# A change to a kernel

A Trainium2 kernel in raw Bass. Each change is traced through the code before it is run; then its result is given, and at the end why.

## The inputs

The reference program's inputs, by name, type and shape:

~~~text
x: float32 [6250, 96]
src: int32 [200000]
dst: int32 [200000]
edge_attr_32: float32 [200000, 32]
L0_gnn_W1: float32 [96, 96]
L0_gnn_b1: float32 [96]
L0_gnn_W2: float32 [96, 96]
L0_gnn_b2: float32 [96]
L0_gnn_ln_in_w: float32 [96]
L0_gnn_ln_in_b: float32 [96]
L0_gnn_ln_out_w: float32 [96]
L0_gnn_ln_out_b: float32 [96]
L1_gnn_W1: float32 [96, 96]
L1_gnn_b1: float32 [96]
L1_gnn_W2: float32 [96, 96]
L1_gnn_b2: float32 [96]
L1_gnn_gamma: float32 [96]
L1_gnn_beta: float32 [96]
L1_gnn_eps: float32 [1]
L2_gnn_W0: float32 [96, 96]
L2_gnn_b0: float32 [96]
L2_gnn_g0: float32 [96]
L2_gnn_be0: float32 [96]
L2_gnn_W1: float32 [96, 96]
L2_gnn_b1: float32 [96]
L2_gnn_g1: float32 [96]
L2_gnn_be1: float32 [96]
L3_gnn_W1_msg: float32 [96, 96]
L3_gnn_W1_edge: float32 [32, 96]
L3_gnn_W1_root: float32 [96, 96]
L3_gnn_b1: float32 [96]
L3_gnn_W2_msg: float32 [96, 96]
L3_gnn_W2_edge: float32 [32, 96]
L3_gnn_W2_root: float32 [96, 96]
L3_gnn_b2: float32 [96]
~~~

## The kernel

This version passes the check below. Parts that the changes do not touch are left out, as marked.

~~~python
from contextlib import ExitStack
import concourse.bass as bass
from concourse import mybir
P = 128
N = 6250
E = 200000
D = 96
DE = 32
NT = (N + P - 1) // P
GT = 4
NG = (NT + GT - 1) // GT
TT = NG * GT
TAIL = N - (NT - 1) * P
QUAD = 4 * P
CH = 16
HALF = CH * P
BODIES = (E + 2 * HALF - 1) // (2 * HALF)
HALVES = 2 * BODIES
EP = HALVES * HALF
# ... lines 20 to 23 left out
W = 8
WPT = P // W
WINDOWS = NT * WPT
READ = 3
KEYW = 512
BLOCK = 32
BLOCKS = HALF // BLOCK
PAIR = 2
POOL_LOADS = 4
# ... lines 33 to 39 stand in the diff
AX = mybir.AxisListType
F32 = mybir.dt.float32
BF16 = mybir.dt.bfloat16
F16 = mybir.dt.float16
I32 = mybir.dt.int32
# ... lines 45 to 51 left out
KINDS = [SUM, SUM, SUM, SUM, SUM, MAX, MAX]
def gnn_program(nc, a, out):
    with ExitStack() as ctx:
        def sb(name, shape, dt=F32):
            return ctx.enter_context(nc.sbuf_tensor(name, shape, dt))
        def ps(name, shape, dt=F32):
            return ctx.enter_context(nc.psum_tensor(name, shape, dt))
        def sem(name):
            return ctx.enter_context(nc.semaphore(name))
        table_d = nc.dram_tensor("table_scratch", (NT * P, D), F32, kind="Internal").ap()
        scan_d = nc.dram_tensor("scan_scratch", (EP, D), F32, kind="Internal").ap()
# ... lines 63 to 69 stand in the diff
        V = sb("V", [P, TT, D])
        Z = sb("Z", [P, TT, D])
        rows = sb("rows", [P, len(ROWS), D])
        mats = sb("mats", [D, len(MATS), D])
        emats = sb("emats", [DE, 2, D])
        gin_eps = sb("gin_eps", [P, 1])
# ... lines 76 to 80 left out
        ident = sb("ident", [P, P])
        upper = sb("upper", [P, P])
        ones = sb("ones", [P, P])
        real_row = sb("real_row", [P, 1])
        zero_b = sb("zero_b", [P, P], BF16)
        count = sb("count", [P, TT])
# ... lines 87 to 89 left out
        dinv = sb("dinv", [P, TT])
        last_row = sb("last_row", [P, TT], U32)
        last_a = sb("last_a", [P, TT], I32)
        last_b = sb("last_b", [P, TT], I32)
        mean = sb("mean", [P, TT])
        rstd = sb("rstd", [P, TT])
# ... lines 96 to 110 stand in the diff
        used = [0]
        def carve(parts, shape, dt=F32):
# ... lines 113 to 119 stand in the diff
                piece = piece.bitcast(dt)
# ... lines 121 to 128 stand in the diff
        ea = carve(DE, [2, HALF])
        ring = carve(P, [SLOTS * 4, D])
        scan = carve(D, [2, QUAD])
        stored = carve(P, [2, CH, D])
# ... lines 133 to 163 stand in the diff
        hi_f = U[:, :, :].rearrange("p t d -> p (t d)")[:, HALVES * CH:2 * HALVES * CH]
        cur_i = V[:, :, :].rearrange("p t d -> p (t d)").bitcast(I32)[0:HALVES, 0:HALF]
        prev_i = V[:, :, :].rearrange("p t d -> p (t d)").bitcast(I32)[0:HALVES, HALF:2 * HALF]
# ... lines 167 to 169 left out
        psT = ps("psT", [P, QUAD])
        psM = ps("psM", [P, QUAD])
        psX = ps("psX", [P, QUAD])
# ... lines 173 to 187 left out
        s_v = sem("vector_chain")
# ... lines 189 to 191 left out
        s_from_pe = sem("tensor_to_vector")
        s_src = sem("src_loaded")
        s_keys = sem("edge_keys_made")
# ... lines 195 to 204 stand in the diff
        s_deg = sem("degrees_done")
        s_hotw = sem("window_one_hots_made")
        s_win = sem("window_counts_done")
# ... lines 208 to 215 stand in the diff
        class EdgeSems:
            def __init__(self, kind):
                self.tbl = sem(f"{kind}_table_ready")
                self.tblw = sem(f"{kind}_table_written")
                self.idx = [sem(f"{kind}_idx_landed_{h}") for h in range(2)]
                self.keep = [sem(f"{kind}_keep_landed_{h}") for h in range(2)]
                self.ea = [sem(f"{kind}_edge_attr_landed_{h}") for h in range(2)]
                self.g = [sem(f"{kind}_gathered_{s}") for s in range(SLOTS)]
# ... lines 224 to 237 left out
        s_lo = sem("linear_product_copied")
        s_outr = sem("output_ready")
        s_out = sem("output_stored")
        def node(t):
            return t[:, 0:NT, :]
# ... lines 243 to 246 left out
        def row(name):
            return rows[:, ROWS.index(name), :]
# ... lines 249 to 253 left out
        NODE_HALVES = [(0, SPLIT), (SPLIT, NT)]
# ... lines 255 to 271 left out
        def _(sp):
# ... lines 273 to 288 left out
            sp.dma_start(gin_eps[:, :], a["L1_gnn_eps"].partition_broadcast(P)).then_inc(s_param, 16)
# ... lines 290 to 292 left out
            sp.wait_ge(s_keys, 1)
            sp.dma_start(keys_d.rearrange("(h e) k -> h (e k)", e=HALF), edge_keys.rearrange("p e k -> p (e k)")
# ... lines 295 to 302 stand in the diff
                    sp.sem_inc(s_turn, 1)
                    for j in range(POOL_LOADS, WPT):
                        load_window(sp, d, buf, j, s_kl)
# ... lines 306 to 315 stand in the diff
                    for r in range(RING):
                        d = sp.snap(i * RING + r)
                        sp.wait_ge(s_dag, i * RING + (NT * k + r + 1))
                        sp.sem_inc(s_turn, 1)
                        sp.dma_start(adj[:, r, :, :].rearrange("p t c -> p (t c)"), adj_tile(d)
                                     ).then_inc(s_at[r], 16)
                sp.wait_ge(s_dag, NT * k + NT)
                sp.dma_start(adj[:, 0, :, :].rearrange("p t c -> p (t c)"), adj_tile(NT - 1)
                             ).then_inc(s_at[0], 16)
            def conv_loads(k):
                kind = KINDS[k]
                s_, n = conv_sems(k)
                base = 8 * BODIES * n
# ... lines 329 to 331 left out
                with sp.Fori(0, BODIES) as it:
                    for h in range(2):
                        half = sp.snap(it * 2 + h)
                        sp.wait_ge(s_.fwd, it * 8 + (base + 4 * h + 4))
                        sp.wait_ge(s_.scan, it * 8 + (base + 4 * h + 4))
                        sp.sem_inc(s_turn, 1)
                        sp.dma_start(idx[:, h, :], a["src_chunks"][bass.ds(half, 1), :, :].rearrange("a p c -> p (a c)")
                                     ).then_inc(s_.idx[h], 16)
                        sp.dma_start(keep[:, h, :], flag_d[kind][bass.ds(half, 1), :].rearrange("a e -> (a e)")
                                     .partition_broadcast(D)).then_inc(s_.keep[h], 16)
# ... lines 342 to 348 stand in the diff
                for k in range(5):
                    conv_loads(k)
# ... lines 351 to 358 left out
        def _(pool):
            nc.gpsimd.iota(iota_i[:, :], pattern=[[1, P]], base=0, channel_multiplier=0).then_inc(s_iota, 1)
            nc.gpsimd.iota(part_i[:, :], pattern=[[0, 1]], base=0, channel_multiplier=1).then_inc(s_iota, 1)
            nc.gpsimd.iota(window_i, pattern=[[1, WINDOWS]], base=0, channel_multiplier=0).then_inc(s_iota, 1)
            nc.gpsimd.iota(window_key_i, pattern=[[KEYW, WINDOWS]], base=0, channel_multiplier=0).then_inc(s_iota, 1)
# ... lines 364 to 371 stand in the diff
                for j in range(POOL_LOADS):
                    load_window(pool, d, buf, j, s_pkl)
            def relative_keys(d, buf, turn):
                pool.wait_ge(s_kl[buf], turn * (16 * (WPT - POOL_LOADS)) + 16 * (WPT - POOL_LOADS))
                pool.wait_ge(s_pkl[buf], turn * (16 * POOL_LOADS) + 16 * POOL_LOADS)
                pool.wait_ge(s_hotw, d * WPT + WPT)
                pool.sem_inc(s_turn, 1)
                own_window = window_key[:, bass.ds(d * WPT, WPT)].unsqueeze(2).to_broadcast([P, WPT, READ])
# ... lines 380 to 387 stand in the diff
                    relative_keys(i * 2, 0, i)
# ... lines 389 to 396 stand in the diff
                with pool.Fori(0, BODIES) as it:
                    for h in range(2):
                        pool.wait_ge(s_.idx[h], it * 16 + (16 * BODIES * n + 16))
                        pool.wait_ge(s_.fwd, it * 8 + (8 * BODIES * n + 4 * h + 4))
                        pool.sem_inc(s_turn, 1)
# ... lines 402 to 407 left out
                pool.wait_ge(s_.st[1], 16 * (BODIES * (n + 1) + 1))
                for t in range(NT):
# ... lines 410 to 416 stand in the diff
                gathers(k)
        @block.tensor
        def _(pe):
            for s_ in edge_sems:
                pe.sem_inc(s_.fwd, 8)
                pe.sem_inc(s_.back, 2)
            pe.sem_inc(s_win, 4)
            pe.sem_inc(s_deg, 2)
            pe.sem_inc(s_lateru, 2)
            pe.sem_inc(s_dag, RING)
            pe.sem_inc(s_hotu, 2)
            pe.sem_inc(s_lt, 2)
            pe.sem_inc(s_lm, 2)
            pe.wait_ge(s_const, 1)
            half_w = WINDOWS // 2
            def count_blocks(c, b, start, stop):
# ... lines 433 to 439 stand in the diff
            count_blocks(0, 0, True, False)
            with pe.Fori(0, BLOCKS // 2 - 1) as i:
# ... lines 442 to 454 stand in the diff
                    for j in range(WPT):
                        pe.wait_ge(s_hotw, d * WPT + (j + 2 * WPT + 1))
                        pe.wait_ge(s_wev, d * WPT + (j + 1))
                        for c in range(READ):
                            last = nc.tensor.matmul(banks[j % 4][:, 0:NT * W],
# ... lines 460 to 462 left out
                        last.then_inc(s_win, 1)
                        if j == WPT // 2 and before is not None:
                            degrees(before, 1 - buf)
                count_windows(0, 0)
                with pe.Fori(0, NT // 2) as i:
# ... lines 468 to 475 stand in the diff
                with pe.Fori(0, BODIES) as it:
                    for h in range(2):
                        pe.wait_ge(s_hot, it * 2 + (h + 1))
                        for c in range(CH):
                            last = nc.tensor.matmul(hist, hot_lo[:, h, c, :], hot_hi[:, h, c, :], start=False,
# ... lines 481 to 497 stand in the diff
                    for t in range(NT):
                        last = nc.tensor.matmul(psF[r % 2][:, 0:PARTS * D], adj[:, r, t, :],
                                                parts[:, t, :, :].rearrange("p s d -> p (s d)"),
                                                start=(t == 0), stop=(t == NT - 1))
                    last.then_inc(s_dag, 1)
                full = NT // RING
                with pe.Fori(0, full) as i:
                    for r in range(RING):
                        tile(i, r, i * 16 + 16 * ((full + (r == 0)) * k + 1))
                tile(full, 0, 16 * (full + 1) * (k + 1))
            def linear(j):
                src, w, dst = LIN[j]
                base = NG * j
                def turn(g, b):
                    pe.wait_ge(s_stage, g + (base + 1))
                    pe.wait_ge(s_yt, g + (base + 1))
                    for t in range(GT):
                        last = nc.tensor.transpose(psF[b][0:D, t * P:(t + 1) * P], stage[:, b, t, :], ident[:, :])
# ... lines 516 to 531 left out
            def conv(k):
                s_, n = conv_sems(k)
                base = 8 * BODIES * n
                def feature_major(it, s):
# ... lines 536 to 542 left out
                    for c in range(4):
# ... lines 544 to 547 left out
                        else:
                            last = nc.tensor.transpose(psF[b][0:D, c * P:(c + 1) * P], rows_in, ident[:, :])
                    last.then_inc(s_.fwd, 1)
                def edge_major(it, s):
# ... lines 552 to 554 left out
                    for c in range(4):
                        last = nc.tensor.transpose(psB[b][:, c * D:(c + 1) * D], scan[:, b, c * P:(c + 1) * P],
# ... lines 557 to 565 left out
            for what, n in STEPS:
                if what == "lin":
                    linear(n)
# ... lines 569 to 575 stand in the diff
                if (what, n) == ("lin", 3):
                    for i in range(2):
# ... lines 578 to 581 left out
        def _(act):
# ... lines 583 to 598 left out
            def linear(j):
                src, w, dst = LIN[j]
                base = NG * j
                act.wait_ge(s_lin, j + 1)
                def stage_group(g, b):
                    act.wait_ge(s_lt, g + (base + 1))
                    nc.scalar.copy(stage[:, b, :, :], src[:, bass.ds(g * GT, GT), :]).then_inc(s_stage, 1)
                def copy_turned(g, b):
                    act.wait_ge(s_lt, g + (base + 3))
                    act.wait_ge(s_lm, g + (base + 1))
                    nc.scalar.copy(yT[:, b, :], psF[b][0:D, :]).then_inc(s_yt, 1)
                stage_group(0, 0)
                with act.Fori(0, NG // 2) as i:
                    stage_group(i * 2 + 1, 1)
                    copy_turned(i * 2, 0)
                    stage_group(i * 2 + 2, 0)
                    copy_turned(i * 2 + 1, 1)
# ... lines 616 to 629 stand in the diff
                    act.wait_ge(s_deg, d + 1)
                    for j in range(WPT):
                        act.wait_ge(s_win, d * WPT + (j + 5))
                        nc.scalar.copy(built[:, buf, :, j * W:(j + 1) * W],
                                       banks[j % 4][:, 0:NT * W].rearrange("p (t w) -> p t w", w=W)).then_inc(s_wev, 1)
                    act.wait_ge(s_wev, d * WPT + (WPT + 4))
                    act.dma_start(adj_tile(d), built[:, buf, :, :].rearrange("p t c -> p (t c)")
                                  ).then_inc(s_ast[buf], 16)
                tile_pairs(act, collect)
            def conv(k):
                s_, n = conv_sems(k)
                base = 8 * BODIES * n
                with act.Fori(0, BODIES) as it:
                    for s in range(SLOTS):
                        h, q, b = s // 4, s % 4, s % 2
                        if q == 0:
                            act.wait_ge(s_.st[h], it * 16 + (16 * BODIES * n + 16))
                        act.wait_ge(s_.back, it * 8 + (base + s + 3))
                        nc.scalar.copy(stored[:, h, q * 4:(q + 1) * 4, :],
                                       psB[b][:, 0:4 * D].rearrange("p (c d) -> p c d", d=D)).then_inc(s_.evac, 1)
                        if q == 3:
                            act.wait_ge(s_.evac, it * 8 + (base + s + 3))
                            act.dma_start(
# ... lines 653 to 667 stand in the diff
            square_and_root(H)
            square_and_root(U)
# ... lines 670 to 695 left out
        def _(dve):
            chained, handed, to_pe = [0], [0], [0]
            V_ = nc.vector
            def link(ins):
                chained[0] += 1
                ins.then_inc(s_v, 1)
                dve.wait_ge(s_v, chained[0])
# ... lines 703 to 710 left out
            for s_ in edge_sems:
                dve.sem_inc(s_.scan, 8)
            dve.sem_inc(s_hotw, 2 * WPT)
            dve.sem_inc(s_dev, 2)
# ... lines 715 to 721 stand in the diff
            V_.tensor_copy(window_key, window_key_i)
            V_.tensor_copy(iota_f[:, :], iota_i[:, :])
# ... lines 724 to 727 left out
            V_.tensor_scalar(real_row[:, :], part_f[:, :], float(TAIL), None, ALU.is_lt).then_inc(s_const, 1)
            dve.wait_ge(s_prev, 48)
# ... lines 730 to 741 stand in the diff
            link(V_.tensor_scalar(key_t, src_i, P - 1, None, ALU.bitwise_and))
            V_.tensor_copy(edge_keys[:, :, 1], key_t).then_inc(s_keys, 1)
# ... lines 744 to 755 left out
            dve.wait_ge(s_lateru, BLOCKS + 2)
            half_w = WINDOWS // 2
            for bank in range(2):
                part = slice(bank * half_w, (bank + 1) * half_w)
                link(V_.tensor_copy(read_blocks[:, part], psF[bank][0:1, 0:half_w]))
                V_.tensor_scalar(first_edge[:, part], read_blocks[:, part], float(BLOCK), float(EP - READ * P),
# ... lines 762 to 781 stand in the diff
                            e = j * READ + c
                            last = V_.tensor_scalar(hot_key[:, j % 4, c, :], place_h, own_key[:, buf, e:e + 1], None,
                                                    ALU.is_equal)
                        last.then_inc(s_hotw, 1)
                tile_pairs(dve, one_hots)
# ... lines 787 to 800 stand in the diff
                link(V_.memset(hot_hi, 0.0))
                dve.wait_ge(s_dst, 16)
                link(V_.tensor_scalar(lo_i, dst_i, P - 1, None, ALU.bitwise_and))
                link(V_.tensor_copy(lo_f, lo_i))
                link(V_.tensor_scalar(lo_i, dst_i, 7, None, ALU.logical_shift_right))
                link(V_.tensor_copy(hi_f, lo_i))
                with dve.Fori(0, BODIES) as it:
                    for h in range(2):
                        dve.wait_ge(s_hotu, it * 2 + (h + 1))
                        for c in range(CH):
                            e = it * (2 * CH) + (h * CH + c)
                            V_.tensor_scalar(hot_lo[:, h, c, :], iota_b[:, :], lo_f[:, bass.ds(e, 1)], None,
                                             ALU.is_equal)
                            last = V_.tensor_scalar(hot_hi[:, h, c, 0:TT], iota_b[:, 0:TT], hi_f[:, bass.ds(e, 1)],
                                                    None, ALU.is_equal)
# ... lines 816 to 838 stand in the diff
            scalar_turn()
            V_.reciprocal(dinv[:, 0:NT], dinv[:, 0:NT])
# ... lines 841 to 855 left out
            def layernorm(dst, src, w=None, b=None, relu=False):
# ... lines 857 to 866 left out
                else:
                    link(V_.tensor_tensor(node(dst), node(dst), per_node(rstd), ALU.mult))
# ... lines 869 to 875 stand in the diff
                def group(g, b):
                    dve.wait_ge(s_lm, g + (base + 3))
                    to = dst[:, bass.ds(g * GT, GT), :]
                    product = psB[b][:, 0:GT * D].rearrange("p (t d) -> p t d", d=D)
                    if scaled:
                        factor = dinv[:, bass.ds(g * GT, GT)].unsqueeze(2).to_broadcast([P, GT, D])
# ... lines 882 to 911 stand in the diff
                    link(V_.memset(scan[:, :, :], 0.0))
                base = 8 * BODIES * n
                op0, op1 = (ALU.add, ALU.max) if KINDS[k] == MAX else (ALU.mult, ALU.add)
                dve.sem_inc(s_.tbl, 1)
                if meanwhile is not None:
                    meanwhile()
                with dve.Fori(0, BODIES) as it:
                    for s in range(SLOTS):
                        h, q, b = s // 4, s % 4, s % 2
                        if q == 0:
                            dve.wait_ge(s_.keep[h], it * 16 + (16 * BODIES * n + 16))
                        dve.wait_ge(s_.fwd, it * 8 + (base + s + 9))
                        dve.wait_ge(s_.back, it * 8 + (base + s + 1))
                        dve.wait_ge(s_.scan, it * 8 + (base + s + 8))
                        V_.tensor_tensor_scan(scan[:, b, :], keep[:, h, q * QUAD:(q + 1) * QUAD], psF[b][0:D, :],
# ... lines 927 to 940 stand in the diff
                link(V_.tensor_tensor(node(t), node(t), per_node(dinv), ALU.mult))
            def add(dst, x, y):
                link(V_.tensor_tensor(node(dst), node(x), node(y), ALU.add))
# ... lines 944 to 954 stand in the diff
            link(V_.tensor_scalar(node(U), node(U), 0.0, None, ALU.max))
            gcn(1, 1, "L0_gnn_b2")
# ... lines 957 to 965 stand in the diff
            linear(3)
            add_row(V, "L1_gnn_b2")
            def clear_tail(t):
                link(V_.tensor_scalar(t[:, NT - 1, :], t[:, NT - 1, :], real_row[:, 0:1], None, ALU.mult))
            def feature_sums(t, i):
                link(V_.tensor_reduce(bn_a[:, :], node(t).rearrange("p t d -> p d t"), AX.X, ALU.add))
                dve.sem_inc(s_to_pe, 1)
# ... lines 973 to 1026 left out
~~~

## The check

Each version is built for the chip and then run in the instruction-level simulator with its race detector on. The run must end, and the outputs must be finite and agree with the reference within bounds. A version can fail by a data race, a semaphore race, a deadlock, NaN or inf, wrong values, a read of memory that it has not written, or a refusal by the build. The simulator fills memory that was never written with NaN and refuses most reads of bytes that still belong to an earlier tile. The race detector takes semaphore waits and drains, with what follows from them, as order. Queue order serves between TensorE's matmuls and transposes, except in the row-tile case below; on another engine it does not order a compute instruction's write after an earlier compute instruction's read, whatever the distance. It also counts as data races, when nothing orders them, two engines on one PSUM bank and 32-partition quadrant, reads included; two matmuls from different row tiles of one tiling mode into one bank and quadrant; and two Pool instructions in which different Q7 cores both read or both write the same 16 partitions, the cores being counted from each operand's start partition. A wait on an engine's compute instruction covers its earlier compute instructions. Most reads of SBUF or PSUM bytes last written under another tensor's name are refused, padding included.

## Change 1, to the kernel above

~~~diff
--- before.py
+++ after.py
@@ -33,7 +33,9 @@
 ABLK = NT * P
 SPLIT = (NT + 1) // 2
 RING = 4
-PARTS = 3
+PARTS = 2
+TOP = 14
+LEAST_EXPONENT = 20
 assert NT * W <= KEYW and NT % 2 == 1 and READ * P % BLOCK == 0 and NT % RING == 1 and NG % 2 == 1
 ALU = mybir.AluOpType
 ACT = mybir.ActivationFunctionType
@@ -63,7 +65,7 @@
         flag_d = [nc.dram_tensor(f"flag_scratch_{n}", (HALVES, HALF), BF16, kind="Internal").ap()
                   for n in ("sum", "max")]
         keys_d = nc.dram_tensor("edge_keys_scratch", (EP, 2), F32, kind="Internal").ap()
-        adj_d = nc.dram_tensor("adjacency_scratch", (NT * P, ABLK), BF16, kind="Internal").ap()
+        adj_d = nc.dram_tensor("adjacency_scratch", (NT * P, ABLK), F16, kind="Internal").ap()
         X = sb("X", [P, TT, D])
         H = sb("H", [P, TT, D])
         U = sb("U", [P, TT, D])
@@ -96,15 +98,20 @@
         bn_a = sb("bn_a", [P, D])
         bn_b = sb("bn_b", [P, D])
         bn_c = sb("bn_c", [P, D])
-        ones_b = sb("ones_b", [P, 1], BF16)
+        ones_h = sb("ones_h", [P, 1], F16)
         first_edge = sb("first_edge", [1, WINDOWS], I32)
         read_blocks = sb("read_blocks", [1, WINDOWS])
-        windows_f = sb("windows_f", [1, 1])
-        windows_i = sb("windows_i", [1, 1], I32)
-        real_count = sb("real_count", [P, TT])
-        most = sb("most", [P, 1])
         regular_f = sb("regular_f", [1, 1])
         regular_i = sb("regular_i", [1, 1], I32)
+        peaks = sb("peaks", [P, NG])
+        peak = sb("peak", [P, 1])
+        top = sb("top", [1, 1])
+        exponent = sb("exponent", [1, 1])
+        exponent_i = sb("exponent_i", [1, 1], I32)
+        powers = sb("powers", [1, 2])
+        powers_f = sb("powers_f", [1, 2])
+        powers_i = sb("powers_i", [1, 2], I32)
+        scales = sb("scales", [P, 2])
         stage = sb("stage", [P, 2, GT, D])
         yT = sb("yT", [D, 2, GT * P])
         region = sb("region", [P, (RING * ABLK + NT * PARTS * D) // 2])
@@ -113,7 +120,7 @@
             size = 1
             for n in shape:
                 size *= n
-            words = size // (2 if dt == BF16 else 1)
+            words = size // (2 if dt in (BF16, F16) else 1)
             piece = region[0:parts, used[0]:used[0] + words]
             used[0] += words
             if dt != F32:
@@ -121,8 +128,8 @@
             names = "abcd"[:len(shape)]
             return piece.rearrange(f"p ({' '.join(names)}) -> p {' '.join(names)}",
                                    **{n: v for n, v in zip(names[1:], shape[1:])})
-        adj = carve(P, [RING, NT, P], BF16)
-        parts = carve(P, [NT, PARTS, D], BF16)
+        adj = carve(P, [RING, NT, P], F16)
+        parts = carve(P, [NT, PARTS, D], F16)
         used[0] = 0
         idx = carve(P, [2, CH], U32)
         keep = carve(D, [2, HALF], BF16)
@@ -133,31 +140,31 @@
         used[0] = 0
         hot_lo = carve(P, [2, CH, P], BF16)
         hot_hi = carve(P, [2, CH, 64], BF16)
+        used[0] = 0
+        built = carve(P, [2, NT, P], F16)
+        hot_src = carve(P, [4, P, PAIR * READ], F16)
+        hot_key = carve(P, [4, READ, NT * W], F16)
+        keys = carve(P, [2, WPT * READ, 2])
+        own_key = carve(P, [2, WPT * READ])
+        place_h16 = carve(P, [2, WPT * READ], F16)
+        build_end = used[0]
+        window_h = carve(P, [WINDOWS], F16)
+        window_key = carve(P, [WINDOWS])
+        window_i = carve(P, [WINDOWS], I32)
+        window_key_i = carve(P, [WINDOWS], I32)
+        place_rep = carve(P, [P, PAIR * READ], F16)
+        place_rep_i = carve(P, [P, PAIR * READ], I32)
+        later = carve(HALVES, [2, 2, WINDOWS], F16)
+        end_i = carve(HALVES, [2, BLOCKS], I32)
+        end_f = carve(HALVES, [2, BLOCKS])
+        place_h = window_h[:, 0:NT * W]
+        used[0] = 0
         same = carve(HALVES, [HALF], BF16)
         newseg = carve(HALVES, [HALF], BF16)
         src_i = carve(HALVES, [HALF], I32)
         key_i = carve(HALVES, [HALF], I32)
         key_t = carve(HALVES, [HALF], I32)
-        used[0] += 1024
-        set_up_end = used[0]
-        window_h = carve(P, [WINDOWS], BF16).bitcast(F16)
-        window_key = carve(P, [WINDOWS])
-        window_i = carve(P, [WINDOWS], I32)
-        window_key_i = carve(P, [WINDOWS], I32)
-        place_rep = carve(P, [P, PAIR * READ], BF16)
-        place_rep_i = carve(P, [P, PAIR * READ], I32)
-        later = carve(HALVES, [2, 2, WINDOWS], BF16)
-        end_i = carve(HALVES, [2, BLOCKS], I32)
-        end_f = carve(HALVES, [2, BLOCKS])
-        place_h = window_h[:, 0:NT * W]
-        used[0] = 0
-        built = carve(P, [2, NT, P], BF16)
-        hot_src = carve(P, [4, P, PAIR * READ], BF16)
-        hot_key = carve(P, [4, READ, NT * W], BF16)
-        keys = carve(P, [2, WPT * READ, 2])
-        own_key = carve(P, [2, WPT * READ])
-        place_b = carve(P, [2, WPT * READ], BF16)
-        assert used[0] <= set_up_end
+        assert used[0] <= build_end
         dst_i = H[:, :, :].rearrange("p t d -> p (t d)").bitcast(I32)[:, 0:HALVES * CH]
         lo_i = H[:, :, :].rearrange("p t d -> p (t d)").bitcast(I32)[:, HALVES * CH:2 * HALVES * CH]
         lo_f = U[:, :, :].rearrange("p t d -> p (t d)")[:, 0:HALVES * CH]
@@ -195,10 +202,10 @@
         s_keysw = sem("edge_keys_written")
         s_later = sem("block_ends_compared")
         s_lateru = sem("block_ends_counted")
-        s_windows = sem("window_reads_decided")
-        s_most = sem("most_edges_made")
-        s_mostt = sem("most_edges_turned")
-        s_mode = sem("mode_decided")
+        s_regular = sem("path_decided")
+        s_peak = sem("peak_or_powers_made")
+        s_peakt = sem("peak_turned_or_powers_spread")
+        s_tail = sem("sums_taken_on")
         s_kl = [sem(f"keys_landed_{b}") for b in range(2)]
         s_pkl = [sem(f"keys_landed_by_pool_{b}") for b in range(2)]
         s_prep = sem("window_keys_made_relative")
@@ -208,8 +215,9 @@
         s_wev = sem("window_counts_copied")
         s_ast = [sem(f"adjacency_stored_{h}") for h in range(2)]
         s_at = [sem(f"adjacency_landed_{r}") for r in range(RING)]
-        s_left = sem("table_or_remainder_ready")
-        s_cut = sem("part_rounded")
+        s_scales = sem("table_and_scales_ready")
+        s_cut = sem("first_part_rounded")
+        s_rest = sem("second_part_rounded")
         s_dag = sem("product_done")
         s_dev = sem("product_summed")
         s_turn = sem("turns")
@@ -295,8 +303,8 @@
                          ).then_inc(s_keysw, 16)
             sp.wait_ge(s_flagw, 32)
             sp.wait_ge(s_keysw, 16)
-            sp.wait_ge(s_windows, 1)
-            windows_fit = sp.value_load(windows_i[0:1, 0:1], min_val=0, max_val=1)
+            sp.wait_ge(s_regular, 1)
+            regular = sp.value_load(regular_i[0:1, 0:1], min_val=0, max_val=1)
             def build_loads():
                 def load_windows(d, buf, turn):
                     sp.wait_ge(s_prep, d + 1)
@@ -306,10 +314,8 @@
                 tile_pairs(sp, load_windows)
                 sp.wait_ge(s_ast[0], 16 * (NT // 2 + 2))
                 sp.wait_ge(s_ast[1], 16 * (NT // 2 + 1))
-            with sp.If(windows_fit == 1):
+            with sp.If(regular == 1):
                 build_loads()
-            sp.wait_ge(s_mode, 1)
-            mode = sp.value_load(regular_i[0:1, 0:1], min_val=0, max_val=1)
             def product_loads(k):
                 sp.wait_ge(s_dag, NT * k + RING)
                 with sp.Fori(0, NT // RING) as i:
@@ -342,7 +348,7 @@
                         if kind == MAX:
                             sp.dma_start(ea[:, h, :], a["edge_attr_halves"][bass.ds(half, 1), :, :].rearrange(
                                 "a f e -> f (a e)")).then_inc(s_.ea[h], 16)
-            with sp.If(mode == 1):
+            with sp.If(regular == 1):
                 for k in range(5):
                     product_loads(k)
             with sp.Else():
@@ -364,8 +370,8 @@
             nc.gpsimd.iota(place_rep_i, pattern=[[1, P], [0, PAIR * READ]], base=0, channel_multiplier=0
                            ).then_inc(s_iota, 1)
             pool.sem_inc(s_prep, 2)
-            pool.wait_ge(s_windows, 1)
-            windows_fit = pool.value_load(windows_i[0:1, 0:1], min_val=0, max_val=1)
+            pool.wait_ge(s_regular, 1)
+            regular = pool.value_load(regular_i[0:1, 0:1], min_val=0, max_val=1)
             def load_windows(d, buf):
                 pool.wait_ge(s_prep, d + 1)
                 pool.sem_inc(s_turn, 1)
@@ -380,8 +386,8 @@
                 nc.gpsimd.tensor_tensor(own_key[:, buf, :].rearrange("p (j c) -> p j c", c=READ),
                                         keys[:, buf, :, 0].rearrange("p (j c) -> p j c", c=READ),
                                         own_window, ALU.subtract)
-                nc.gpsimd.tensor_copy(place_b[:, buf, :], keys[:, buf, :, 1]).then_inc(s_prep, 1)
-            with pool.If(windows_fit == 1):
+                nc.gpsimd.tensor_copy(place_h16[:, buf, :], keys[:, buf, :, 1]).then_inc(s_prep, 1)
+            with pool.If(regular == 1):
                 load_windows(0, 0)
                 with pool.Fori(0, NT // 2) as i:
                     load_windows(i * 2 + 1, 1)
@@ -389,8 +395,6 @@
                     load_windows(i * 2 + 2, 0)
                     relative_keys(i * 2 + 1, 1, i)
                 relative_keys(NT - 1, 0, NT // 2)
-            pool.wait_ge(s_mode, 1)
-            mode = pool.value_load(regular_i[0:1, 0:1], min_val=0, max_val=1)
             def gathers(k):
                 s_, n = conv_sems(k)
                 pool.wait_ge(s_.tblw, 16 * (n + 1))
@@ -410,7 +414,7 @@
                     nc.gpsimd.indirect_dma_start(
                         Z[:, t, :], None, scan_d, bass.IndirectOffsetOnAxis(ap=last_row[:, t:t + 1], axis=0)
                     ).then_inc(s_.agg, 16)
-            with pool.If(mode == 0):
+            with pool.If(regular == 0):
                 for k in range(5):
                     gathers(k)
             for k in (5, 6):
@@ -433,7 +437,7 @@
                 pe.wait_ge(s_later, c + 1)
                 for end, of_end in enumerate((psF, psB)):
                     for bank in range(2):
-                        last = nc.tensor.matmul(of_end[bank][0:1, 0:half_w], ones_b[0:HALVES, :],
+                        last = nc.tensor.matmul(of_end[bank][0:1, 0:half_w], ones_h[0:HALVES, :],
                                                 later[:, b, end, bank * half_w:(bank + 1) * half_w],
                                                 start=start, stop=stop)
                 last.then_inc(s_lateru, 1)
@@ -442,13 +446,13 @@
                 count_blocks(i * 2 + 1, 1, False, False)
                 count_blocks(i * 2 + 2, 0, False, False)
             count_blocks(BLOCKS - 1, 1, False, True)
-            pe.wait_ge(s_windows, 1)
-            windows_fit = pe.value_load(windows_i[0:1, 0:1], min_val=0, max_val=1)
+            pe.wait_ge(s_regular, 1)
+            regular = pe.value_load(regular_i[0:1, 0:1], min_val=0, max_val=1)
             def build():
                 def degrees(d, buf):
                     pe.wait_ge(s_wev, d * WPT + (WPT + 4))
                     for t in range(NT):
-                        last = nc.tensor.matmul(psX[:, bass.ds(d, 1)], built[:, buf, t, :], ones_b[:, :],
+                        last = nc.tensor.matmul(psX[:, bass.ds(d, 1)], built[:, buf, t, :], ones_h[:, :],
                                                 start=(t == 0), stop=(t == NT - 1))
                     last.then_inc(s_deg, 1)
                 def count_windows(d, buf, before=None):
@@ -468,8 +472,6 @@
                     count_windows(i * 2 + 1, 1, i * 2)
                     count_windows(i * 2 + 2, 0, i * 2 + 1)
                 degrees(NT - 1, 0)
-                pe.wait_ge(s_most, 1)
-                nc.tensor.transpose(psT[0:1, 0:P], most[:, :], ident[:, :]).then_inc(s_mostt, 1)
             def histogram():
                 hist = psX[:, 0:64]
                 nc.tensor.matmul(hist, zero_b[:, :], zero_b[:, 0:64], start=True, stop=False)
@@ -481,17 +483,19 @@
                                                     stop=False)
                         last.then_inc(s_hotu, 1)
                 nc.tensor.matmul(hist, zero_b[:, :], zero_b[:, 0:64], start=False, stop=True).then_inc(s_hist, 1)
-            with pe.If(windows_fit == 1):
+            with pe.If(regular == 1):
                 build()
-            pe.wait_ge(s_mode, 1)
-            mode = pe.value_load(regular_i[0:1, 0:1], min_val=0, max_val=1)
-            with pe.If(mode == 0):
+            with pe.If(regular == 0):
                 histogram()
             pe.wait_ge(s_cnt, 1)
             nc.tensor.matmul(psT[:, 0:TT], upper[:, :], count[:, :], start=True, stop=True)
             nc.tensor.matmul(psM[:, 0:TT], ones[:, :], count[:, :], start=True, stop=True).then_inc(s_pre, 1)
             def product(k):
-                pe.wait_ge(s_cut, 6 * (k + 1))
+                pe.wait_ge(s_peak, 2 * k + 1)
+                nc.tensor.transpose(psT[0:1, 0:P], peak[:, :], ident[:, :]).then_inc(s_peakt, 1)
+                pe.wait_ge(s_peak, 2 * k + 2)
+                nc.tensor.matmul(psM[:, 0:2], ones[0:1, :], powers[:, :], start=True, stop=True).then_inc(s_peakt, 1)
+                pe.wait_ge(s_rest, 2 * (k + 1))
                 def tile(i, r, landed):
                     pe.wait_ge(s_at[r], landed)
                     pe.wait_ge(s_dev, i * RING + (NT * k + r + 1))
@@ -569,7 +573,7 @@
                 elif KINDS[n] == MAX:
                     conv(n)
                 else:
-                    with pe.If(mode == 1):
+                    with pe.If(regular == 1):
                         product(n)
                     with pe.Else():
                         conv(n)
@@ -616,14 +620,10 @@
                 copy_turned(NG - 1, 0)
             def cut(k):
                 table = H if k == 2 else V
-                for part in range(PARTS):
-                    for half, (t0, t1) in enumerate(NODE_HALVES):
-                        if (part, half) == (0, 0):
-                            act.wait_ge(s_left, 5 * k + 1)
-                        elif part > 0:
-                            act.wait_ge(s_left, 5 * k + 2 * part + half)
-                        of = table if part == 0 else Z
-                        nc.scalar.copy(parts[:, t0:t1, part, :], of[:, t0:t1, :]).then_inc(s_cut, 1)
+                act.wait_ge(s_scales, k + 1)
+                for t0, t1 in NODE_HALVES:
+                    nc.scalar.activation(parts[:, t0:t1, 0, :], table[:, t0:t1, :], ACT.Copy, scale=scales[:, 0:1]
+                                         ).then_inc(s_cut, 1)
             def build():
                 def collect(d, buf, turn):
                     act.wait_ge(s_ast[buf], turn * 16 + 16)
@@ -653,15 +653,13 @@
                                 scan_d.rearrange("(i p c) d -> i p (c d)", p=P, c=CH)[bass.ds(it * 2 + h, 1), :, :]
                                 .rearrange("a p m -> p (a m)"),
                                 stored[:, h, :, :].rearrange("p c d -> p (c d)")).then_inc(s_.st[h], 16)
-            act.wait_ge(s_windows, 1)
-            windows_fit = act.value_load(windows_i[0:1, 0:1], min_val=0, max_val=1)
-            with act.If(windows_fit == 1):
+            act.wait_ge(s_regular, 1)
+            regular = act.value_load(regular_i[0:1, 0:1], min_val=0, max_val=1)
+            with act.If(regular == 1):
                 build()
-            act.wait_ge(s_mode, 1)
-            mode = act.value_load(regular_i[0:1, 0:1], min_val=0, max_val=1)
             from_vector(lambda: nc.scalar.activation(dinv[:, 0:NT], dinv[:, 0:NT], ACT.Sqrt))
             def sums(k):
-                with act.If(mode == 1):
+                with act.If(regular == 1):
                     cut(k)
                 with act.Else():
                     conv(k)
@@ -715,7 +713,7 @@
             dve.sem_inc(s_lo, 2)
             V_.memset(zero_b[:, :], 0.0)
             V_.memset(ones[:, :], 1.0)
-            V_.memset(ones_b[:, :], 1.0)
+            V_.memset(ones_h[:, :], 1.0)
             dve.wait_ge(s_iota, 5)
             V_.tensor_copy(window_h, window_i)
             V_.tensor_copy(place_rep, place_rep_i)
@@ -730,12 +728,12 @@
             link(V_.tensor_tensor(same, cur_i, prev_i, ALU.is_equal))
             V_.tensor_scalar(newseg, same, -NEG, NEG, ALU.mult, ALU.add).then_inc(s_flag, 1)
             dve.wait_ge(s_src, 16)
-            window_bits, key_bits, place_bits = W.bit_length() - 1, KEYW.bit_length() - 1, 7
+            window_bits, key_bits, place_h16its = W.bit_length() - 1, KEYW.bit_length() - 1, 7
             link(V_.tensor_scalar(key_i, cur_i, window_bits, key_bits, ALU.logical_shift_right,
                                   ALU.logical_shift_left))
             link(V_.tensor_scalar(key_t, cur_i, W - 1, None, ALU.bitwise_and))
             link(V_.tensor_tensor(key_i, key_i, key_t, ALU.bitwise_or))
-            link(V_.tensor_scalar(key_t, src_i, place_bits, window_bits, ALU.logical_shift_right,
+            link(V_.tensor_scalar(key_t, src_i, place_h16its, window_bits, ALU.logical_shift_right,
                                   ALU.logical_shift_left))
             link(V_.tensor_tensor(key_i, key_i, key_t, ALU.bitwise_or))
             link(V_.tensor_copy(edge_keys[:, :, 0], key_i))
@@ -762,20 +760,20 @@
                                  ALU.mult, ALU.min)
                 link(V_.tensor_tensor(read_blocks[:, part], psB[bank][0:1, 0:half_w], read_blocks[:, part],
                                       ALU.subtract))
-            link(V_.tensor_reduce(windows_f[:, :], read_blocks[:, 0:WINDOWS - 1], AX.X, ALU.max))
-            link(V_.tensor_scalar(windows_f[:, :], windows_f[:, :], float(READ * P // BLOCK), None, ALU.is_le))
-            link(V_.tensor_copy(windows_i[:, :], windows_f[:, :]))
+            link(V_.tensor_reduce(regular_f[:, :], read_blocks[:, 0:WINDOWS - 1], AX.X, ALU.max))
+            link(V_.tensor_scalar(regular_f[:, :], regular_f[:, :], float(READ * P // BLOCK), None, ALU.is_le))
+            link(V_.tensor_copy(regular_i[:, :], regular_f[:, :]))
             dve.wait_ge(s_flagw, 32)
             dve.wait_ge(s_keysw, 16)
-            dve.sem_inc(s_windows, 1)
-            windows_fit = dve.value_load(windows_i[0:1, 0:1], min_val=0, max_val=1)
+            dve.sem_inc(s_regular, 1)
+            regular = dve.value_load(regular_i[0:1, 0:1], min_val=0, max_val=1)
             def build():
                 def one_hots(d, buf, turn):
                     dve.wait_ge(s_prep, d + 3)
                     for j in range(WPT):
                         dve.wait_ge(s_win, d * WPT + (j + 1))
                         if j % PAIR == 0:
-                            places = place_b[:, buf, j * READ:(j + PAIR) * READ].unsqueeze(1)
+                            places = place_h16[:, buf, j * READ:(j + PAIR) * READ].unsqueeze(1)
                             V_.tensor_tensor(hot_src[:, j // PAIR % 4, :, :], place_rep,
                                              places.to_broadcast([P, P, PAIR * READ]), ALU.is_equal)
                         for c in range(READ):
@@ -787,14 +785,6 @@
                 dve.wait_ge(s_deg, NT + 2)
                 V_.memset(count[:, NT:TT], 0.0)
                 link(V_.tensor_copy(count[:, 0:NT], psX[:, 0:NT]))
-                link(V_.tensor_copy(real_count[:, 0:NT], count[:, 0:NT]))
-                link(V_.tensor_scalar(real_count[:, NT - 1:NT], real_count[:, NT - 1:NT], real_row[:, 0:1], None,
-                                      ALU.mult))
-                V_.tensor_reduce(most[:, :], real_count[:, 0:NT], AX.X, ALU.max).then_inc(s_most, 1)
-                dve.wait_ge(s_mostt, 1)
-                link(V_.tensor_reduce(regular_f[:, :], psT[0:1, 0:P], AX.X, ALU.max))
-                link(V_.tensor_scalar(regular_f[:, :], regular_f[:, :], 256.0, None, ALU.is_lt))
-                link(V_.tensor_copy(regular_i[:, :], regular_f[:, :]))
                 dve.wait_ge(s_ast[0], 16 * (NT // 2 + 2))
                 dve.wait_ge(s_ast[1], 16 * (NT // 2 + 1))
             def histogram():
@@ -816,23 +806,15 @@
                         last.then_inc(s_hot, 1)
                 dve.wait_ge(s_hist, 1)
                 link(V_.tensor_copy(count[:, :], psX[:, 0:TT]))
-            link(V_.memset(regular_i[:, :], 0))
             before = chained[0]
-            with dve.If(windows_fit == 1):
-                build()
-            after_build = chained[0]
+            with dve.If(regular == 0):
+                histogram()
+            after = chained[0]
             chained[0] = before
             with dve.Else():
-                dve.sem_inc(s_v, after_build - before)
-            chained[0] = after_build
-            dve.sem_inc(s_mode, 1)
-            mode = dve.value_load(regular_i[0:1, 0:1], min_val=0, max_val=1)
-            before = chained[0]
-            with dve.If(mode == 0):
-                histogram()
-            after_histogram = chained[0]
-            with dve.Else():
-                dve.sem_inc(s_v, after_histogram - before)
+                build()
+                dve.sem_inc(s_v, after - chained[0])
+            chained[0] = after
             dve.sem_inc(s_cnt, 1)
             V_.tensor_scalar(has_edge[:, :], count[:, :], 0.0, None, ALU.is_gt)
             link(V_.tensor_scalar(dinv[:, :], count[:, :], 1.0, None, ALU.add))
@@ -869,7 +851,7 @@
                 if w is not None:
                     link(V_.tensor_tensor(node(dst), node(dst), per_feature(row(w)), ALU.mult))
                     link(V_.tensor_tensor(node(dst), node(dst), per_feature(row(b)), ALU.add))
-            def linear(j, scaled=False):
+            def linear(j, scaled=False, peaked=False):
                 dst = LIN[j][2]
                 base = NG * j
                 dve.sem_inc(s_lin, 1)
@@ -882,30 +864,66 @@
                         V_.tensor_tensor(to, product, factor, ALU.mult).then_inc(s_lo, 1)
                     else:
                         V_.tensor_copy(to, product).then_inc(s_lo, 1)
+                    if peaked:
+                        dve.wait_ge(s_lo, g + (base + 3))
+                        V_.tensor_reduce(peaks[:, bass.ds(g, 1)], to, AX.XY, ALU.max, apply_absolute_value=True)
                 with dve.Fori(0, NG // 2) as i:
                     for b in range(2):
                         group(i * 2 + b, b)
                 group(NG - 1, 0)
                 dve.wait_ge(s_lo, base + NG + 2)
-            def product(k):
+            def gcn_tail(bias):
+                def ops(d, tiles):
+                    return [lambda: V_.scalar_tensor_tensor(U[:, tiles, :], Z[:, tiles, :], scales[:, 1:2],
+                                                            V[:, tiles, :], ALU.mult, ALU.add),
+                            lambda: V_.scalar_tensor_tensor(U[:, tiles, :], U[:, tiles, :], dinv[:, d],
+                                                            row(bias).unsqueeze(1), ALU.mult, ALU.add)]
+                return ops
+            def gin_tail():
+                def ops(d, tiles):
+                    return [lambda: V_.tensor_scalar(Z[:, tiles, :], Z[:, tiles, :], scales[:, 1:2], None, ALU.mult),
+                            lambda: V_.scalar_tensor_tensor(U[:, tiles, :], H[:, tiles, :], gin_eps[:, 0:1],
+                                                            Z[:, tiles, :], ALU.mult, ALU.add)]
+                return ops
+            def product(k, tail_ops):
                 table = H if k == 2 else V
-                dve.sem_inc(s_left, 1)
-                for part in range(PARTS - 1):
-                    for half, (t0, t1) in enumerate(NODE_HALVES):
-                        dve.wait_ge(s_cut, 6 * k + 2 * part + half + 1)
-                        of = table if part == 0 else Z
-                        V_.tensor_tensor(Z[:, t0:t1, :], of[:, t0:t1, :], parts[:, t0:t1, part, :], ALU.subtract
-                                         ).then_inc(s_left, 1)
+                if k == 2:
+                    link(V_.tensor_reduce(peak[:, :], node(table), AX.XY, ALU.max, apply_absolute_value=True))
+                else:
+                    link(V_.tensor_reduce(peak[:, :], peaks[:, :], AX.X, ALU.max))
+                dve.sem_inc(s_peak, 1)
+                dve.wait_ge(s_peakt, 2 * k + 1)
+                link(V_.tensor_reduce(top[:, :], psT[0:1, 0:P], AX.X, ALU.max))
+                link(V_.tensor_scalar(exponent_i[:, :], top[:, :].bitcast(I32), 23, None, ALU.logical_shift_right))
+                link(V_.tensor_copy(exponent[:, :], exponent_i[:, :]))
+                link(V_.tensor_scalar(exponent[:, :], exponent[:, :], float(LEAST_EXPONENT), None, ALU.max))
+                V_.tensor_scalar(powers_f[:, 0:1], exponent[:, :], -1.0, float(254 + TOP), ALU.mult, ALU.add)
+                link(V_.tensor_scalar(powers_f[:, 1:2], exponent[:, :], float(TOP), None, ALU.subtract))
+                link(V_.tensor_copy(powers_i[:, :], powers_f[:, :]))
+                link(V_.tensor_scalar(powers[:, :].bitcast(I32), powers_i[:, :], 23, None, ALU.logical_shift_left))
+                dve.sem_inc(s_peak, 1)
+                dve.wait_ge(s_peakt, 2 * k + 2)
+                link(V_.tensor_copy(scales[:, :], psM[:, 0:2]))
+                dve.sem_inc(s_scales, 1)
+                for half, (t0, t1) in enumerate(NODE_HALVES):
+                    dve.wait_ge(s_cut, 2 * k + half + 1)
+                    V_.scalar_tensor_tensor(parts[:, t0:t1, 1, :], table[:, t0:t1, :], scales[:, 0:1],
+                                            parts[:, t0:t1, 0, :], ALU.mult, ALU.subtract).then_inc(s_rest, 1)
                 def tile(i, r, d):
-                    dve.wait_ge(s_dag, i * RING + (NT * k + r + RING + 1))
+                    done = i * RING + (NT * k + r + 1)
+                    dve.wait_ge(s_dag, done + RING)
                     V_.tensor_reduce(Z[:, d, :].rearrange("p a d -> p (a d)"),
                                      psF[r % 2][:, 0:PARTS * D].rearrange("p (s d) -> p d s", d=D), AX.X, ALU.add
                                      ).then_inc(s_dev, 1)
+                    dve.wait_ge(s_dev, done + 2)
+                    first, second = tail_ops(d, d)
+                    first().then_inc(s_tail, 1)
+                    dve.wait_ge(s_tail, done)
+                    second()
                 with dve.Fori(0, NT // RING) as i:
                     for r in range(RING):
                         tile(i, r, bass.ds(i * RING + r, 1))
                 tile(NT // RING, 0, slice(NT - 1, NT))
-                dve.wait_ge(s_dev, NT * (k + 1) + 2)
             def conv(k, meanwhile=None):
                 s_, n = conv_sems(k)
                 if n == 0:
@@ -927,14 +945,16 @@
                                               scan[:, 1 - b, QUAD - 1:QUAD], op0, op1).then_inc(s_.scan, 1)
                 dve.wait_ge(s_.agg, 16 * NT * (n + 1))
                 link(V_.tensor_tensor(node(Z), node(Z), per_node(has_edge), ALU.mult))
-            def sums(k):
+            def sums(k, tail_ops, whole_tail):
                 before = chained[0]
-                with dve.If(mode == 0):
-                    conv(k)
+                with dve.If(regular == 1):
+                    product(k, tail_ops)
+                    link(V_.memset(scales[:, 0:1], 0.0))
                 after = chained[0]
                 chained[0] = before
                 with dve.Else():
-                    product(k)
+                    conv(k)
+                    whole_tail()
                     dve.sem_inc(s_v, after - chained[0])
                 chained[0] = after
             def scale(t):
@@ -944,11 +964,12 @@
             def add_row(t, name):
                 link(V_.tensor_tensor(node(t), node(t), per_feature(row(name)), ALU.add))
             def gcn(j, k, bias):
-                linear(j, scaled=True)
-                sums(k)
-                add(U, Z, V)
-                scale(U)
-                add_row(U, bias)
+                def whole_tail():
+                    add(U, Z, V)
+                    scale(U)
+                    add_row(U, bias)
+                linear(j, scaled=True, peaked=True)
+                sums(k, gcn_tail(bias), whole_tail)
             layernorm(H, X, relu=True)
             layernorm(U, H, "L0_gnn_ln_in_w", "L0_gnn_ln_in_b")
             gcn(0, 0, "L0_gnn_b1")
@@ -957,9 +978,9 @@
             layernorm(H, U, "L0_gnn_ln_out_w", "L0_gnn_ln_out_b")
             add(X, X, H)
             layernorm(H, X, relu=True)
-            sums(2)
             link(V_.tensor_scalar(gin_eps[:, :], gin_eps[:, :], 1.0, None, ALU.add))
-            link(V_.scalar_tensor_tensor(node(U), node(H), gin_eps[:, 0:1], node(Z), ALU.mult, ALU.add))
+            sums(2, gin_tail(), lambda: link(V_.scalar_tensor_tensor(node(U), node(H), gin_eps[:, 0:1], node(Z),
+                                                                     ALU.mult, ALU.add)))
             linear(2)
             link(V_.tensor_tensor(node(U), node(V), per_feature(row("L1_gnn_b1")), ALU.add))
             link(V_.tensor_scalar(node(U), node(U), 0.0, None, ALU.max))
~~~

### Trace

1. Hunks in order.
   - Constants: `PARTS` goes 3 to 2; `TOP`, `LEAST_EXPONENT` are new.
   - DRAM: `adj_d` becomes F16.
   - SBUF: `ones_h`, `peaks`, `peak`, `top`, `exponent`, `powers`, `scales` and others are added; `most`, `real_count`, `windows_*` go.
   - `region` shrinks and its overlays move: build buffers first, key set-up over them.
   - Semaphores: `s_windows`, `s_most`, `s_mostt`, `s_mode`, `s_left` go; `s_regular`, `s_peak`, `s_peakt`, `s_tail`, `s_scales`, `s_rest` come.
   - SP and Pool: one flag, `s_mode` waits removed.
   - PE: F16 ones, no `most` transpose, one flag, peak transpose into psT and power spread into psM.
   - ACT: scaled `cut`.
   - DVE: one flag decided before the build, histogram or build, `peaked` linear, new `product` with tails, `sums` with branches swapped, `gin_eps` add moved.

2. Does the new `region` hold everything? NT = 49, ABLK = 6272. Words: (4·6272 + 49·2·96)/2 = 17248. The build block is 6272 + 1536 + 2352 + 192 + 96 + 48 = 10496. The window buffers, `later` and ends bring it to 16216. The edge path is 32 + 2048 + 4096 + 3072 + 1024 + 3072 = 13344, with 8 slots. Set-up is 8192, under the asserted 10496. All fit.

3. Can the Pool iotas hit the set-up data? `window_i` and its neighbours start at word 11672, set-up ends at 8192. They are disjoint. Build writers of words 0 to 10496 come after `s_regular`, which DVE raises after `dve.wait_ge(s_flagw, 32)` and `dve.wait_ge(s_keysw, 16)`; the set-up contents are consumed by then.

4. Removed waits, SP first. Before, SP stood at `sp.wait_ge(s_mode, 1)` ahead of the product loads, and DVE raised `s_mode` only after `build()`, which has `dve.wait_ge(s_deg, NT + 2)`. Now SP goes from `build_loads()` straight to `product_loads(0)`. What still holds it?
   - `sp.wait_ge(s_ast[0], 16 * (NT // 2 + 2))` is 416: 25 stores plus one preset of 16, which ACT's `turn * 16 + 16` wait implies. The other wait is 400. So all stores of `built` have landed.
   - `sp.wait_ge(s_dag, NT * k + RING)` is 4, given at the start by `pe.sem_inc(s_dag, RING)`. The per-tile waits for i = 0 are 1, 2, 3, 4, also met at once.
   - So SP writes `adj[:, 0]`, words 0 to 3135, right after the stores land.

5. Who else uses words 0 to 3135 then? `built[:, 0]` is exactly those words (49·128/2 = 3136), holding tile 48, whose buffer is 48 % 2 = 0. PE's `degrees(NT - 1, 0)` reads it as stationary operand in 49 matmuls, after `pe.wait_ge(s_wev, d * WPT + (WPT + 4))`, 788. ACT issues the store of tile 48 after the same value of `s_wev`. Thus the store and the degree matmuls both start from one event.

6. Does the store of tile 48 imply its degrees? ACT's `act.wait_ge(s_deg, d + 1)` is 49 for d = 48. With `pe.sem_inc(s_deg, 2)`, 49 means 47 tiles, up to tile 46. Tile 47's degrees run at j = 8 of tile 48, ahead of later matmuls whose `s_win` ACT awaits, so they are covered. Tile 48's degrees come after every `s_win` increment; the first increment to report them is that of `s_deg`, and SP waits on no `s_deg`, nor on any later PE increment, before these loads. Nothing orders the DMA write into `adj[:, 0]` after the PE reads of `built[:, 0]`.

7. Are the other overlaid readers covered? The tile 48 store needs `s_wev`, hence `s_win`, hence matmul reads of `hot_src` and `hot_key`, hence the DVE and Pool instructions before them. `window_h`, `window_key` and `keys` under slots 2 and 3 are therefore free. `parts` is written after `s_scales`, which DVE raises after its own `s_deg` wait. The hole is `built[:, 0]` alone.

8. Pool after the flag: in the regular branch it goes to the MAX gathers, held by `s_.tblw`. ACT goes to `from_vector`, whose lines are left out, and PE to `s_cnt`, raised by DVE after the build. These close.

9. DVE chain counts. Histogram makes 6 links, build 1, so `dve.sem_inc(s_v, after - chained[0])` adds 5. `product` makes 9 plus the `scales` memset, 10; conv 0 makes 2 plus 3 tail links, and the pad is 5. Both branches agree.

10. `product` counts. `s_peak` is 2k + 1 then 2k + 2, `s_peakt` the same, `s_cut` 2k + half + 1, `s_rest` 2(k + 1). Tile 0: `done` = 1, `s_dag` wait 5 with preset 4, `s_dev` wait 3 with preset 2, `s_tail` wait 1. The middle tile i = 6, r = 0 gives 25; the last tile, 49. No cycle appears.

11. Is `peaks` safe? In `group(12, 0)` the reduce into `peaks[:, 12]` follows the `s_lo` wait and carries no increment. Then `dve.wait_ge(s_lo, base + NG + 2)` covers the copy before it, not the reduce. `link(V_.tensor_reduce(peak[:, :], peaks[:, :], ...))` reads that column next, with no printed wait between. The Trainium skill's VectorE page says the drain does not make a same-engine read after write safe. This is a second unordered pair.

12. Operands: the Copy activation with a `[P, 1]` scale and fp16 output in SBUF is legal by the ScalarE page. The spread matmul has K = 1 and N = 2, one bank. `scalar_tensor_tensor` inputs begin at partition 0. Whether the builder takes `AX.XY` with `apply_absolute_value` is not shown.

13. The values: powers are 2^(14 − e) and its inverse by exponent bits, clamped at 20; two fp16 parts keep about 22 bits. Counts in fp16 are exact to 2048, which the 384-read window bound satisfies.

14. Weighing: the unordered DMA load over `built[:, 0]` against tile 48's degree matmuls is met first and follows from the removed `s_mode` wait; the `peaks` read comes later and is of the same class. The forecast is a data race reported on the SBUF region at the start of the first product's loads.

Verdict before the run: it fails with a data race (chance of passing: 5 in 100).

### Result

The version failed with a data race.

~~~text
RaceCondition: Single-core race (core 0)
WRITE(region) without proper synchronization with prior op READ(region) which is PE instruction #4961, but this WRITE is only synchronized with PE instructions through #4960. The current op is SDMA packets on HWDGE queue of SP (qSPDynamicHW) engines 0,1,2,3,4,5,6,7,8,9,10,11,12,13,14,15 (#629 on engine 0).
Prior Instruction I-4115 :  PE Matmult wait:S[window_counts_copied]>=788 out=[dt.float32@psX_set+48:[[512, 128], [1, 1]]] in=[dt.float16@ones_h_set:[[1, 128], [1, 1]], dt.float16@region_set:[[34496, 128], [1, 128]]] start_tensor_calc=True stop_tensor_calc=False tile_size=(128, 128) tile_position=(0, 0) 
Current Instruction I-805 :  SP DMACopy out=[dt.float16@region_set:[[34496, 128], [1, 6272]], R64[SP_bcreg0_lo:SP_bcreg0_hi]] in=[dt.float16@adjacency_scratch_set:R[SP_tmp_803][[6272, 128], [1, 6272]], R64[SP_bcreg0_lo:SP_bcreg0_hi]] queue=qSPDynamicHW mode=Copy oob_is_err=True cce_op=AluOpType.bypass single_packet=False ant_dge_precooked=True  update:S[adjacency_landed_0]+=16
~~~

## Trying a fix

Step 6: I-4115, PE #4961, is the first degree matmul of tile 48 (`psX+48`, wait 788); I-805 loads `adj[:, 0]`. SP needs `s_deg` at NT + 2 = 51. Step 11's `peaks` read, the same kind of missing order, gets a linked instruction before it.

~~~diff
--- before.py
+++ after.py
@@ -315,4 +315,5 @@
                 sp.wait_ge(s_ast[0], 16 * (NT // 2 + 2))
                 sp.wait_ge(s_ast[1], 16 * (NT // 2 + 1))
+                sp.wait_ge(s_deg, NT + 2)
             with sp.If(regular == 1):
                 build_loads()
@@ -891,4 +892,5 @@
                     link(V_.tensor_reduce(peak[:, :], node(table), AX.XY, ALU.max, apply_absolute_value=True))
                 else:
+                    link(V_.memset(peak[:, :], 0.0))
                     link(V_.tensor_reduce(peak[:, :], peaks[:, :], AX.X, ALU.max))
                 dve.sem_inc(s_peak, 1)
~~~

The preset 2 and 49 increments make 51, so the load follows every degree matmul, and no PE step before that count needs the load. The linked memset covers the last `peaks` reduce; PE's read of the old `peak` was already awaited through `s_peakt`. The branch pad is computed, so the extra link balances. A later fault in the new product, or in left-out lines, remains the main risk. Chance of passing: 81 in 100.

The patched version passed the check.

The pass confirms that `sp.wait_ge(s_deg, NT + 2)` closes the reported race; the patched version was not run on a chip. That wait cures the fault and gives up only the overlap of the first adjacency loads with the last degree matmuls. The `memset` of `peak` was not tested alone, so its need is not proven; a link on the last `peaks` reduce in `linear` would order the same read.

## Why change 1 failed

The deciding rule is the check's: between queues only semaphore waits and drains, with what follows from them, count as order. Before the change, `s_mode` gave that order: DVE raised it after `build()`, which waits for the degrees. The Trainium skill's big-picture page calls unsynchronised access to the same memory a real hazard, so a chip could get wrong degrees; how often its timing would do so is not run.

The trace in hindsight. The forecast was right. Steps 4 to 6 decided it, and their 788, 416, 400 and the `s_deg` count of 49 all recount.

Step 7 is false in "`window_h`, `window_key` and `keys` under slots 2 and 3": slot 3 begins at word 9408, and these begin at 10496, 10888 and 10160, so all lie under slot 3 alone. Its conclusion stands.

Step 8 leans on left-out lines for `from_vector`. Step 12's doubt about `AX.XY` with `apply_absolute_value` is settled: the patched version keeps it and passed.

Step 11's second fault, the unordered read of `peaks[:, 12]`, was not reported. The patched version orders it, so whether the check would have refused it was not run.

To carry over. When a change removes a shared wait such as `s_mode`, list every access that it ordered before a later access to the same bytes, overlays included, and find what still orders each pair; a wait that the store out of a buffer has landed shows that another engine has finished reading that buffer only where that reading is itself ordered before the store.
